# A change to a kernel

A Trainium2 kernel in Tile for eight cores. Each change is traced through the code before it is run; then its result is given, and at the end why.

## The inputs

From the reference program:

~~~python
kernel_name = 'mk_decoder_postln_d1_seqx_r8_92580d'
~~~

The reference program's inputs, by name, type and shape, before any split over the cores:

~~~text
x: bfloat16 [32, 56, 128]
ctx_1024: bfloat16 [32, 1500, 128]
L0_attn_w_qkv: bfloat16 [128, 384]
L0_attn_proj_matrix: bfloat16 [16, 8, 32]
L0_attn_w_out: bfloat16 [128, 128]
L0_attn_b_out: bfloat16 [128]
L0_xattn_Wq: bfloat16 [128, 128]
L0_xattn_bq: bfloat16 [128]
L0_xattn_Wk: bfloat16 [128, 128]
L0_xattn_bk: bfloat16 [128]
L0_xattn_Wv: bfloat16 [128, 128]
L0_xattn_bv: bfloat16 [128]
L0_xattn_Wo: bfloat16 [128, 128]
L0_xattn_bo: bfloat16 [128]
L0_ffn_W1: bfloat16 [128, 512]
L0_ffn_b1: bfloat16 [512]
L0_ffn_quantum_phases: bfloat16 [512]
L0_ffn_quantum_weights_real: bfloat16 [512]
L0_ffn_quantum_weights_imag: bfloat16 [512]
L0_ffn_W2: bfloat16 [512, 128]
L0_ffn_b2: bfloat16 [128]
~~~

## The kernel

This version passes the check below.

~~~python
import contextlib
import numpy as np
import ml_dtypes
import concourse.bass as bass
from concourse import mybir
BF = mybir.dt.bfloat16
F32 = mybir.dt.float32
ACT = mybir.ActivationFunctionType
ALU = mybir.AluOpType
ENG = mybir.EngineType
NQ = 56
NB = 4
KC = 125
NC = 12
EPS = 1e-5
MAGIC = 12582912.0
TWO_PI = float(2.0 * np.pi)
SCALE = float(1.0 / np.sqrt(8.0))
def input_shard_spec():
    core = ("core_a", "core_b", "hbm")
    return {"x": (core, None, None), "ctx_1024": (core, None, None)}
def _constants():
    p = np.arange(128)[:, None]
    ident = np.eye(128)
    kvmask = (p // 32 == (np.arange(32)[None] // 8)).astype(np.float32)
    pmask = (p // 8 == np.arange(16)[None]).astype(np.float32)
    eps = np.float32(1e-8)
    parts = []
    for _ in range(3):
        h = np.float32(ml_dtypes.bfloat16(eps))
        parts.append(h)
        eps = np.float32(eps - h)
    zep = np.zeros((128, 32))
    zep[0:3] = np.array(parts)[:, None]
    return np.concatenate([ident, kvmask, pmask, zep], 1).astype(ml_dtypes.bfloat16)
def kernel(tc, ins, outs):
    nc = tc.nc
    out = outs[0]
    x, ctx = ins["x"], ins["ctx_1024"]
    ca = nc.inline_tensor(_constants(), name="masks")
    with contextlib.ExitStack() as es:
        one = es.enter_context(tc.tile_pool(name="one", bufs=1))
        wk = es.enter_context(tc.tile_pool(name="wk", bufs=3))
        pp = es.enter_context(tc.tile_pool(name="pp", bufs=5))
        ps_o = es.enter_context(tc.tile_pool(name="ps_o", bufs=1, space=bass.MemoryType.PSUM))
        ps_m = es.enter_context(tc.tile_pool(name="ps_m", bufs=3, space=bass.MemoryType.PSUM))
        head = es.enter_context(contextlib.ExitStack())
        ps_h = head.enter_context(tc.tile_pool(name="ps_h", bufs=4, space=bass.MemoryType.PSUM))
        es.enter_context(tc.manual_schedule(engines={ENG.PE, ENG.Activation, ENG.DVE, ENG.Pool, ENG.SP}))
        tiles = []
        def mtile(shape, dtype, tag, name):
            tiles.append(name)
            return ps_m.tile(shape, dtype, tag=tag, name=name)
        def mm(o, l, r, start=True, stop=True, **kw):
            return nc.tensor.matmul(o, l, r, start=start, stop=stop, skip_group_check=True, **kw)
        def mmc(o, l, r, start=True, stop=True):
            m = l.shape[-1]
            for j in range(0, m, 32):
                e = min(j + 32, m)
                mm(o[j:e], l[:, j:e], r, start, stop)
        def vcopy(o, i):
            return nc.vector.tensor_copy(out=o, in_=i)
        def acopy(o, i):
            return nc.scalar.copy(out=o, in_=i)
        def flat(t):
            return t.rearrange("p a b -> p (a b)")
        xt = one.tile([128, 2, 128], BF, name="xt")
        nc.vector.memset(xt[:], 0.0)
        xv = x.rearrange("(a b) n d -> b n a d", b=2)
        csa = one.tile([128, 208], BF, name="csa")
        ident, kvmask, pmask = csa[:, 0:128], csa[:, 128:160], csa[:, 160:176]
        zep = csa[:, 176:208]
        wqkv = one.tile([128, 384], BF, name="wqkv")
        proj = one.tile([128, 32], BF, name="proj")
        wraw = one.tile([128, 4, 128], BF, name="wraw")
        wkraw = wraw[:, 3, :]
        wout = one.tile([128, 128], BF, name="wout")
        w1 = one.tile([128, 512], BF, name="w1")
        w2 = one.tile([128, 4, 128], BF, name="w2")
        rows = one.tile([32, 128], BF, name="rows")
        brow = one.tile([128, 3, 128], BF, name="brow")
        b1row = one.tile([128, 512], BF, name="b1row")
        nc.vector.memset(rows[:], 0.0)
        nc.vector.memset(brow[:], 0.0)
        KEY = [0, 0, 0, 4]
        cT = [one.tile([128, 1504], BF, name=f"cT{b}") for b in range(NB)]
        wT = one.tile([128, 2, 128], BF, name="wT")
        wvT, woT = (wT[:, i, :] for i in range(2))
        wkh = one.tile([128, 16, 128], BF, name="wkh")
        wqk = one.tile([128, 16, 128], BF, name="wqk")
        bqb = one.tile([128, NQ], BF, name="bqb")
        cq = one.tile([128, 16], F32, name="cq")
        vv = [one.tile([128, NC, 8, 32], BF, name=f"vv{b}") for b in range(NB)]
        va = [one.tile([128, 4, 64], BF, name=f"va{b}") for b in range(NB)]
        def rows_of(b):
            return slice(64 * (b % 2), 64 * (b % 2) + NQ)
        crows = ctx.rearrange("b k d -> (b k) d")
        def load_ctx(b, lo, hi):
            r = 1500 * b - KEY[b]
            nc.sync.dma_start_transpose(out=cT[b][:, lo:hi], in_=crows[r + lo:r + hi])
        def load_w(e, i, n):
            e.dma_start(out=wraw[:, i, :], in_=ins["L0_xattn_" + n][:, :])
        nc.scalar.preload_act_table_set("natural_log_exp_and_others")
        nc.sync.dma_start(out=csa[:], in_=ca[:, :])
        nc.sync.dma_start(out=xt[0:NQ], in_=xv[0])
        nc.sync.dma_start(out=xt[64:64 + NQ], in_=xv[1])
        nc.gpsimd.dma_start(out=proj[:], in_=ins["L0_attn_proj_matrix"].rearrange("h d f -> (h d) f"))
        nc.sync.dma_start(out=wqkv[:], in_=ins["L0_attn_w_qkv"][:, :])
        load_w(nc.gpsimd, 3, "Wk")
        load_w(nc.gpsimd, 0, "Wv")
        load_w(nc.gpsimd, 1, "Wq")
        nc.gpsimd.dma_start(out=brow[0:1, 0, :], in_=ins["L0_attn_b_out"][None, :])
        nc.gpsimd.dma_start(out=rows[0:1, :], in_=ins["L0_xattn_bq"][None, :])
        load_ctx(0, 0, 752)
        load_ctx(0, 752, 1504)
        nc.sync.dma_start(out=wout[:], in_=ins["L0_attn_w_out"][:, :])
        nc.sync.dma_start(out=rows[1:2, :], in_=ins["L0_xattn_bv"][None, :])
        for i, n in enumerate(("quantum_phases", "quantum_weights_real", "quantum_weights_imag")):
            nc.sync.dma_start(out=rows[4 + 4 * i:8 + 4 * i, :], in_=ins["L0_ffn_" + n].rearrange("(c p) -> c p", p=128))
        load_ctx(1, 0, 1504)
        load_w(nc.sync, 2, "Wo")
        load_ctx(2, 0, 1504)
        load_ctx(3, 0, 1504)
        nc.sync.dma_start(out=brow[0:1, 1, :], in_=ins["L0_xattn_bo"][None, :])
        nc.sync.dma_start(out=brow[0:1, 2, :], in_=ins["L0_ffn_b2"][None, :])
        for g in range(4):
            hs = slice(4 * g, 4 * g + 4)
            nc.gpsimd.tensor_tensor(out=wkh[:, hs], in0=wkraw.unsqueeze(1).broadcast_to([128, 4, 128]),
                                    in1=pmask[:, hs].unsqueeze(2).broadcast_to([128, 4, 128]), op=ALU.mult)
        for b in range(4):
            nc.gpsimd.memset(vv[b][:, :, :, 16:32], 1.0)
        for b in (2, 3):
            nc.gpsimd.memset(va[b][:], 0.0)
            nc.gpsimd.memset(va[b][rows_of(b), :, 32:64], 1.0)
        nc.gpsimd.memset(b1row[:], 0.0)
        mhalf = one.tile([128, 1], F32, name="mhalf")
        nc.vector.memset(mhalf[:], -0.5)
        epsc = one.tile([128, 1], F32, name="epsc")
        nc.vector.memset(epsc[:], EPS)
        ones = one.tile([128, 128], BF, name="ones")
        nc.vector.memset(ones[:], 1.0)
        for b in range(2):
            nc.vector.memset(va[b][:], 0.0)
            nc.vector.memset(va[b][rows_of(b), :, 32:64], 1.0)
        x1b = one.tile([128, 2, 128], BF, name="x1b")
        x2b = one.tile([128, 2, 128], BF, name="x2b")
        x2T = one.tile([128, 2, 128], BF, name="x2T")
        frac = one.tile([128, 2, 4, 128], F32, name="frac")
        ob = one.tile([128, 2, 128], BF, name="ob")
        mine = one.tile([128, 2, 128], BF, name="mine")
        last = one.tile([128, 128], BF, name="last")
        got = one.tile([128, 8, 256], BF, name="got")
        gotl = one.tile([128, 8, 128], BF, name="gotl")
        nc.vector.memset(x1b[:], 0.0)
        pbd = one.tile([128, 16, 32], BF, name="pbd")
        vecs = one.tile([128, 32], F32, name="vecs")
        qbd = [one.tile([128, 16, NQ], BF, name=f"qbd{b}") for b in range(NB)]
        def rstd_of(mv, sl, on_act, name):
            rs = wk.tile([128, 1], F32, tag="rs", name="rs" + name)
            if on_act:
                nc.scalar.activation(out=rs[sl], in_=mv[sl, 1:2], func=ACT.Ln, bias=epsc[sl])
                nc.scalar.activation(out=rs[sl], in_=rs[sl], func=ACT.Exp, scale=-0.5)
            else:
                nc.gpsimd.tensor_scalar(out=rs[sl], in0=mv[sl, 1:2], scalar1=EPS, scalar2=None, op0=ALU.add)
                nc.gpsimd.tensor_tensor(out=rs[sl], in0=rs[sl], in1=mhalf[sl], op=ALU.pow)
            return rs
        def stats(r, sl, name):
            st = wk.tile([128, 6], F32, tag="st", name="st" + name)
            mv = wk.tile([128, 2], F32, tag="mv", name="mv" + name)
            nc.vector.bn_stats(out=st[sl], in_=r)
            nc.vector.bn_aggr(out=mv[sl], in_=st[sl])
            return mv
        def normed(o, py, sl, mv, rs):
            nc.vector.tensor_scalar(out=o, in0=py, scalar1=mv[sl, 0:1], scalar2=rs[sl], op0=ALU.subtract, op1=ALU.mult)
        def transpose(o, i, col):
            k, m = i.shape[0], i.shape[-1]
            idn = ident[0:k, 0:k] if k == 128 or i.base_partition() == 0 else ident[64:64 + k, 64:64 + k]
            if not col:
                return nc.tensor.transpose(o, i, idn)
            for j in range(0, m, 32):
                e = min(j + 32, m)
                nc.tensor.transpose(o[j:e], i[:, j:e], idn)
        def query(b, first, tile, tag):
            pg = []
            if first:
                for u in range(2):
                    pg.append(tile([128, 8, NQ], F32, tag=tag, name="pg"))
                    for h in range(8):
                        mm(pg[u][:, h, :], wkh[:, 8 * u + h, :], bqb[:], h == 0, False)
            x1T = yield
            for u in range(2):
                hs = slice(8 * u, 8 * u + 8)
                if first:
                    for h in range(8):
                        mm(pg[u][:, h, :], wqk[:, 8 * u + h, :], x1T, False, True)
                    (acopy if u else vcopy)(qbd[b][:, hs], pg[u][:])
                else:
                    p = tile([128, 8, NQ], F32, tag=tag, name="pg")
                    for h in range(8):
                        mmc(p[:, h, :], wqk[:, 8 * u + h, :], x1T)
                    nc.vector.tensor_tensor(out=qbd[b][:, hs], in0=p[:], in1=cq[:, hs].unsqueeze(2).broadcast_to([128, 8, NQ]),
                                            op=ALU.add)
                yield
        qf = [one.tile([128, 4, 128], BF, name=f"qf{a}") for a in range(2)]
        kfs = [None, None]
        def features(a, first):
            t_ = (lambda o, i: nc.tensor.transpose(o, i, ident)) if first else (lambda o, i: transpose(o, i, True))
            m_ = mm if first else mmc
            tile, tag = (ps_h.tile, "h") if first else (mtile, "m")
            px = tile([128, 128], BF, tag=tag, name="px")
            t_(px[:], xt[:, a, :])
            xT = wk.tile([128, 128], BF, tag="xT", name="xT")
            vcopy(xT[:], px[:])
            yield 70, 150, 0
            pq = tile([128, 2, 128], F32, tag=tag, name="pq")
            m_(pq[:, 0, :], wqkv[:, 128:256], xT[:])
            m_(pq[:, 1, :], wqkv[:, 0:128], xT[:])
            pv = tile([128, 128], F32, tag=tag, name="pv")
            m_(pv[:], xT[:], wqkv[:, 256:384])
            kqT = wk.tile([128, 2, 128], BF, tag="kqT", name="kqT")
            cp = acopy if first else vcopy
            cp(kqT[:], pq[:])
            for b in (2 * a, 2 * a + 1):
                s = rows_of(b)
                cp(va[b][s, :, 0:32], pv[s].rearrange("p (c j) -> p c j", c=4))
            yield 200, 750, 0
            ke = wk.tile([128, 512], BF, tag="ke", name="ke")
            kr = wk.tile([128, 512], BF, tag="kr", name="kr")
            qe = wk.tile([128, 4, 128], BF, tag="qe", name="qe")
            if first:
                pk = [ps_h.tile([128, 256], F32, tag="h", name="pk") for i in range(2)]
                for i in range(2):
                    mm(pk[i][:], kqT[:, 0, :], flat(pbd[:, 8 * i:8 * i + 8, :]))
            else:
                pk = tile([128, 512], F32, tag=tag, name="pk")
                m_(pk[:], kqT[:, 0, :], flat(pbd[:]))
                nc.scalar.activation(out=ke[:], in_=pk[:], func=ACT.Exp)
                yield 260, 0, 1500
                nc.vector.tensor_scalar(out=ke[:], in0=ke[:], scalar1=1.0, scalar2=None, op0=ALU.min)
                nc.vector.scalar_tensor_tensor(out=kr[:], in0=pk[:], scalar=1.0, in1=ke[:], op0=ALU.add, op1=ALU.max)
            pf = tile([128, 4, 128], F32, tag=tag, name="pf")
            for c in range(4):
                m_(pf[:, c, :], flat(pbd[:, 4 * c:4 * c + 4, :]), kqT[:, 1, :])
            if first:
                for i in range(2):
                    ci, cj = slice(256 * i, 256 * i + 256), slice(256 - 256 * i, 512 - 256 * i)
                    nc.scalar.activation(out=ke[:, ci], in_=pk[i][:], func=ACT.Exp)
                    nc.vector.tensor_scalar(out=kr[:, cj], in0=pk[1 - i][:], scalar1=0.0, scalar2=None, op0=ALU.max)
                nc.vector.tensor_scalar(out=ke[:], in0=ke[:], scalar1=1.0, scalar2=None, op0=ALU.min)
            nc.scalar.activation(out=qe[:], in_=pf[:], func=ACT.Exp)
            kfs[a] = (ke, kr) if first else (kr,)
            yield 270, 950, 600
            nc.vector.tensor_scalar(out=qe[:], in0=qe[:], scalar1=1.0, scalar2=None, op0=ALU.min)
            for w in ((slice(0, 64), slice(64, 128)) if first else (slice(0, 128),)):
                nc.vector.scalar_tensor_tensor(out=qf[a][:, :, w], in0=pf[:, :, w], scalar=1.0, in1=qe[:, :, w],
                                               op0=ALU.add, op1=ALU.max)
                yield 0, 950, 0
        def attend(b, first):
            a, h, sl = b // 2, 64 * (b % 2), rows_of(b)
            w = sl
            tile, tag = (ps_h.tile, "h") if first else (mtile, "m")
            m_ = mm if first else mmc
            pkv = tile([128, 8, 32], F32, tag=tag, name="pkv")
            for c in range(4):
                for i, f in enumerate(kfs[a]):
                    m_(flat(pkv[:, 2 * c:2 * c + 2, :]), f[:, 128 * c:128 * c + 128], va[b][:, c, :],
                       i == 0 and (not first or c == 0), i == len(kfs[a]) - 1)
            km = wk.tile([128, 8, 32], BF, tag="kvm", name="kvm")
            nc.vector.tensor_tensor(out=km[:], in0=pkv[:], in1=kvmask.unsqueeze(1).broadcast_to([128, 8, 32]),
                                    op=ALU.mult)
            yield 140, 340, 0
            pa = tile([128, 2, NQ], F32, tag=tag, name="pa")
            for c in range(4):
                mm(pa[32 * c:32 * c + 32, 1, :], zep, ones[:, 0:NQ], True, False)
            for t in (1, 0):
                for c in range(4):
                    mm(pa[32 * c:32 * c + 32, t, :], km[:, 2 * c + t, :], qf[a][:, c, w], False, True)
            zr = wk.tile([128, NQ], F32, tag="zr", name="zr")
            nc.vector.reciprocal(out=zr[:], in_=pa[:, 1, :])
            aT = wk.tile([128, NQ], BF, tag="aT", name="aT")
            nc.vector.tensor_tensor(out=aT[:], in0=pa[:, 0, :], in1=zr[:], op=ALU.mult)
            if first:
                py = tile([128, 128], F32, tag=tag, name="py")
                m_(py[sl], ones[:, 0:NQ], brow[:, 0, :], True, False)
                m_(py[sl], ident[:, sl], xt[:, a, :], False, False)
            yield 110, 680, 0
            if not first:
                py = tile([128, 128], F32, tag=tag, name="py")
                m_(py[sl], ones[:, 0:NQ], brow[:, 0, :], True, False)
                m_(py[sl], ident[:, sl], xt[:, a, :], False, False)
            m_(py[sl], aT[:], wout[:], False, True)
            mv = stats(py[sl], sl, "a")
            rs = rstd_of(mv, sl, first, "a")
            if not first:
                yield 210, 400, 850
            normed(x1b[sl, a, :], py[sl], sl, mv, rs)
            yield 0, 320, 0
            q = query(b, first, tile, tag)
            next(q)
            if first:
                yield
            pt = tile([128, 128], BF, tag=tag, name="pt")
            if first:
                nc.tensor.transpose(pt[:, sl], x1b[sl, a, :], ident[sl, sl])
            else:
                transpose(pt[:], x1b[:, a, :], True)
            x1T = wk.tile([128, NQ], BF, tag="x1T", name="x1T")
            vcopy(x1T[:], pt[:, sl])
            yield 70, 100, 0
            q.send(x1T[:])
            if not first:
                yield
            next(q)
            yield
        def keys(b, c):
            return cT[b][:, KEY[b] + KC * c:KEY[b] + KC * c + KC]
        def values(b, first):
            for g in range(3):
                p = mtile([128, 4, 128], F32, tag="m", name="pvv")
                for c in range(4):
                    (mm if first else mmc)(p[:KC, c, :], keys(b, 4 * g + c), wvT)
                (acopy if first else vcopy)(vv[b][:KC, 4 * g:4 * g + 4, :, 0:16],
                                            p[:KC].rearrange("k c (g d) -> k c g d", d=16))
                yield 270, 600, 0
        turnb = one.tile([128, 4, NQ], F32, name="turnb")
        def after(b, po, last):
            a, h, sl = b // 2, 64 * (b % 2), rows_of(b)
            col = not last
            oc = wk.tile([128, 4, NQ], BF, tag="oc", name="oc")
            vcopy(flat(oc[:]), po[:])
            yield 0, 350, 0
            pot = mtile([128, 4, 4, 32], BF, tag="m", name="pot")
            for i in range(4):
                transpose(pot[sl, 2 * (i % 2) + i // 2].rearrange("p a b -> p (a b)"), oc[:, i, :], col)
            rec = wk.tile([128, 4, 4], F32, tag="rec", name="rec")
            nc.vector.reciprocal(out=rec[sl], in_=pot[sl, :, :, 16])
            o5 = ob[sl, a, :].rearrange("p (r j s d) -> p r j s d", r=2, j=4, s=2)
            for s in range(2):
                nc.vector.tensor_tensor(out=o5[:, :, :, s, :], in0=pot[sl, 2 * s:2 * s + 2, :, 8 * s:8 * s + 8],
                                        in1=rec[sl, 2 * s:2 * s + 2].unsqueeze(3).broadcast_to([NQ, 2, 4, 8]), op=ALU.mult)
            yield 270, 700, 0
            pt = mtile([128, 128], BF, tag="m", name="pto")
            if last:
                nc.tensor.transpose(pt[:, sl], ob[sl, a, :], ident[sl, sl])
            else:
                transpose(pt[:], ob[:, a, :], True)
            oT = wk.tile([128, NQ], BF, tag="oT", name="oT")
            nc.vector.tensor_scalar(out=oT[:], in0=pt[:, sl], scalar1=vecs[:, 1:2], scalar2=None, op0=ALU.add)
            yield 70, 200, 0
            py = mtile([128, 128], F32, tag="m", name="pyx")
            m_ = mmc if col else mm
            m_(py[sl], ones[:, 0:NQ], brow[:, 1, :], True, False)
            m_(py[sl], ident[:, sl], x1b[:, a, :], False, False)
            m_(py[sl], oT[:], woT, False, True)
            mv = stats(py[sl], sl, "b")
            rs = rstd_of(mv, sl, False, "b")
            yield 210, 400, 850
            normed(x2b[sl, a, :], py[sl], sl, mv, rs)
            yield 0, 320, 0
            pt = mtile([128, 128], BF, tag="m", name="ptx")
            if last:
                nc.tensor.transpose(pt[:, sl], x2b[sl, a, :], ident[sl, sl])
            else:
                transpose(pt[:], x2b[:, a, :], True)
            vcopy(x2T[:, a, sl], pt[:, sl])
            yield 70, 100, 0
            ph = mtile([128, 4, NQ], F32, tag="m", name="ph")
            for c in range(4):
                cs = slice(128 * c, 128 * c + 128)
                m_(ph[:, c, :], b1row[:, cs], ones[:, 0:NQ], True, False)
                m_(ph[:, c, :], w1[:, cs], x2T[:, a, sl], False, True)
            t = wk.tile([128, 4, NQ], F32, tag="t", name="t")
            n = wk.tile([128, 4, NQ], F32, tag="n", name="n")
            e = nc.vector if last else nc.gpsimd
            nc.vector.scalar_tensor_tensor(out=t[:], in0=ph[:], scalar=0.1 / TWO_PI, in1=turnb[:], op0=ALU.mult, op1=ALU.add)
            e.tensor_scalar(out=n[:], in0=t[:], scalar1=MAGIC, scalar2=MAGIC, op0=ALU.add, op1=ALU.subtract)
            e.tensor_tensor(out=frac[:, a, :, sl], in0=t[:], in1=n[:], op=ALU.subtract)
            yield 260, 350, 0
        turn = one.tile([128, 4], F32, name="turn")
        tmp = one.tile([128, 4], F32, name="tmp")
        sc = one.tile([128, 2, 4], F32, name="sc")
        def phases():
            p = nc.gpsimd
            p.tensor_scalar(out=turn[:], in0=vecs[:, 4:8], scalar1=1.0 / TWO_PI, scalar2=None, op0=ALU.mult)
            p.tensor_scalar(out=tmp[:], in0=turn[:], scalar1=MAGIC, scalar2=MAGIC, op0=ALU.add, op1=ALU.subtract)
            p.tensor_tensor(out=sc[:, 0, :], in0=turn[:], in1=tmp[:], op=ALU.subtract)
            p.tensor_scalar(out=sc[:, 1, :], in0=sc[:, 0, :], scalar1=0.25, scalar2=None, op0=ALU.add)
            p.tensor_copy(out=turnb[:], in_=sc[:, 0, :].unsqueeze(2).broadcast_to([128, 4, NQ]))
            p.tensor_scalar(out=tmp[:], in0=sc[:, 1, :], scalar1=MAGIC, scalar2=MAGIC, op0=ALU.add, op1=ALU.subtract)
            p.tensor_tensor(out=sc[:, 1, :], in0=sc[:, 1, :], in1=tmp[:], op=ALU.subtract)
        def load_vecs():
            pv = mtile([128, 32], BF, tag="m", name="pvec")
            nc.tensor.transpose(pv[:], rows[:], ident[0:32, 0:32])
            vcopy(vecs[:], pv[:])
        junk = ps_o.tile([128, 224], F32, tag="o", name="junk")
        def warm(n):
            for _ in range(n):
                mm(junk[:, 0:64], ones[:], ones[:, 0:64])
        def products(g):
            p = ps_h.tile([128, 4, 128], F32, tag="h", name="pqk")
            mm(flat(p[:]), wraw[:, 1, :], flat(wkh[:, 4 * g:4 * g + 4]))
            acopy(wqk[:, 4 * g:4 * g + 4], p[:])
        f0, s0, s1 = features(0, True), attend(0, True), attend(1, False)
        v0 = values(0, True)
        warm(40)
        next(f0)
        for i in range(2):
            hs = slice(8 * i, 8 * i + 8)
            nc.vector.tensor_tensor(
                out=pbd[:, hs], in0=proj[:].unsqueeze(1).broadcast_to([128, 8, 32]),
                in1=pmask[:, hs].unsqueeze(2).broadcast_to([128, 8, 32]), op=ALU.mult)
        warm(9)
        next(f0)
        warm(9)
        next(f0)
        pw = mtile([128, 128], BF, tag="m", name="pw")
        nc.tensor.transpose(pw[:], wraw[:, 0, :], ident)
        acopy(wvT, pw[:])
        products(0)
        products(1)
        next(f0)
        next(s0)
        next(f0)
        products(2)
        next(s0)
        products(3)
        next(v0)
        load_vecs()
        vcopy(bqb[:], vecs[:, 0:1].broadcast_to([128, NQ]))
        next(s0)
        next(s0)
        next(v0)
        next(v0)
        warm(12)
        next(s0)
        warm(8)
        next(s0)
        pw = mtile([128, 128], BF, tag="m", name="pwo")
        nc.tensor.transpose(pw[:], wraw[:, 2, :], ident)
        vcopy(woT, pw[:])
        pw = mtile([128, 16], F32, tag="m", name="pcq")
        for h in range(16):
            mm(pw[:, h:h + 1], wkh[:, h, :], bqb[:, 0:1])
        vcopy(cq[:], pw[:])
        phases()
        head.close()
        main = es.enter_context(contextlib.ExitStack())
        ps_s = main.enter_context(tc.tile_pool(name="ps_s", bufs=2, space=bass.MemoryType.PSUM, reuse_waits="tile"))
        AV_, S_, E_ = 120, 460, 800
        FEATURES = [(70, 150, 0, 1), (200, 750, 0, 2), (260, 0, 0, 1, 478), (270, 800, 0, 1, 478), (0, 820, 0, 0)]
        ATTEND = [(140, 340, 0, 1), (110, 680, 0, 1), (210, 400, 900, 1), (0, 320, 0, 0), (70, 100, 0, 1),
                  (230, 540, 0, 1), (230, 540, 0, 1)]
        VALUES = [(270, 600, 0, 1)] * 3
        AFTER = [(0, 350, 0, 0), (270, 700, 0, 1), (70, 200, 0, 1), (210, 400, 900, 1), (0, 320, 0, 0), (70, 100, 0, 1),
                 (260, 320, 0, 1)]
        side = []
        clock = {"pe": 0, "dve": 0, "act": 0, "start": 0}
        free = [0, 0, 0]
        FAR = 10 ** 9
        def add(g, costs, dls, ready=0):
            side.append({"g": g, "c": list(costs), "d": list(dls), "t": ready, "held": []})
        def begin(e):
            t = max(clock["pe"], e["t"])
            n = e["c"][0][3]
            return max(t, sorted(free)[n - 1]) if n else t
        def part(e):
            t = begin(e)
            p, d, late, n = e["c"][0][:4]
            act = e["c"][0][4] if len(e["c"][0]) > 4 else 0
            next(e["g"], None)
            e["c"].pop(0)
            e["d"].pop(0)
            if p:
                clock["pe"] = t + p
            done = t + p
            if d:
                done = clock["dve"] = max(clock["dve"], t + (p + 190 if p else 0)) + d
            for k in e["held"]:
                free[k] = done
            e["held"] = []
            if act:
                done = clock["act"] = max(clock["act"], t + p + 190) + act
            for _ in range(n):
                k = min(range(3), key=lambda j: free[j])
                free[k] = FAR if late or act else done
                if late or act:
                    e["held"].append(k)
            e["t"] = done + 150 + late
            if not e["c"]:
                next(e["g"], None)
                side.remove(e)
        def step():
            clock["start"] = max(clock["act"], clock["pe"] + 190)
            clock["act"] = clock["start"] + E_
            clock["pe"] += AV_
            while True:
                end = max(clock["act"], clock["start"] + E_) - 190 - S_ + 40
                able = [e for e in side if begin(e) + e["c"][0][0] <= end]
                if not able:
                    break
                part(min(able, key=lambda e: e["d"][0]))
        def scores(prev):
            clock["pe"] = max(clock["pe"], prev + 60) + S_
        def finish(i):
            while True:
                due = [e for e in side if e["d"][0] <= i]
                if not due:
                    break
                part(min(due, key=lambda e: begin(e)))
        def by(last, n, gap=1.0):
            return [last - gap * (n - 1 - i) for i in range(n)]
        def both(f, *more):
            yield from f
            for m in more:
                add(*m, clock["dve"])
        def clears():
            for t in (ob, x2b):
                nc.vector.memset(t[:], 0.0)
            yield
            for h in (NQ, 64 + NQ):
                nc.vector.memset(x2T[:, :, h:h + 8], 0.0)
                nc.vector.memset(frac[:, :, :, h:h + 8], 0.0)
            yield
            for t in (mine, last):
                nc.vector.memset(t[:], 0.0)
            yield
        nc.sync.dma_start(out=b1row[0:1, :], in_=ins["L0_ffn_b1"][None, :])
        nc.sync.dma_start(out=w1[:], in_=ins["L0_ffn_W1"][:, :])
        nc.sync.dma_start(out=w2[:], in_=ins["L0_ffn_W2"].rearrange("(c p) d -> p c d", p=128))
        add(s1, ATTEND, by(11, 7))
        add(values(1, False), VALUES, (13, 17, 21))
        add(clears(), [(0, 300, 0, 0)] * 3, (11, 12, 20))
        add(both(features(1, False), (attend(2, False), ATTEND, by(22, 7, 1.3)), (attend(3, False), ATTEND, by(34, 7, 1.5))),
            FEATURES, by(12, 5))
        add(values(2, False), VALUES, (25, 29, 33))
        add(values(3, False), VALUES, (37, 41, 45))
        pend = []
        cur = [None]
        def flush():
            b, c, pt_ = pend.pop(0)
            if c == 0:
                cur[0] = ps_o.tile([128, 224], F32, tag="o", name=f"po{b}")
            po = cur[0]
            for r in range(2):
                for j in range(4):
                    g = 4 * r + j
                    mm(po[32 * j:32 * j + 32, 112 * r:112 * r + 112], vv[b][:KC, c, g, :], pt_[:KC, 112 * g:112 * g + 112],
                       c == 0 and r == 0, c == NC - 1)
            if c == NC - 1 and b < NB - 1:
                g = after(b, po, False)
                add(g, AFTER, by(12 * b + 26, 7, 1.5), clock["pe"] + 190)
        for b in range(NB):
            for c in range(NC):
                finish(12 * b + c)
                s = ps_s.tile([128, 2, 512], F32, tag="s", name="s")
                pb = pp.tile([128, 896], BF, tag="p", name="p")
                for u in range(2):
                    mmc(s[:KC, u, 0:448], keys(b, c), flat(qbd[b][:, 8 * u:8 * u + 8]))
                scores(clock["start"])
                nc.scalar.activation(out=pb[:KC].rearrange("p (u k) -> p u k", u=2), in_=s[:KC, :, 0:448],
                                     func=ACT.Exp, scale=SCALE)
                pend.append((b, c, pb))
                if len(pend) > 2:
                    flush()
                step()
        while pend:
            flush()
        finish(1000)
        main.close()
        cc = es.enter_context(tc.collective(replica_groups=[list(range(8))], shared_outs=[got[:], gotl[:]], sems=2))
        ps_t = es.enter_context(tc.tile_pool(name="ps_t", bufs=4, space=bass.MemoryType.PSUM, reuse_waits="tile"))
        sn = one.tile([128, 2, 4], F32, name="sn")
        av = one.tile([128, 4], F32, name="av")
        dA = one.tile([128, 4, 128], BF, name="dA")
        sb = one.tile([128, 2, 4, 128], BF, name="sb")
        wr, wi = vecs[:, 8:12], vecs[:, 12:16]
        def amplitudes():
            p = nc.gpsimd
            nc.scalar.activation(out=sn[:], in_=sc[:], func=ACT.Sin, scale=TWO_PI)
            p.tensor_tensor(out=av[:], in0=sn[:, 1, :], in1=wr, op=ALU.mult)
            p.tensor_tensor(out=tmp[:], in0=sn[:, 0, :], in1=wi, op=ALU.mult)
            p.tensor_tensor(out=av[:], in0=av[:], in1=tmp[:], op=ALU.add)
            p.tensor_tensor(out=av[:], in0=av[:], in1=wi, op=ALU.mult)
            p.tensor_scalar(out=av[:], in0=av[:], scalar1=0.1, scalar2=None, op0=ALU.mult)
        def sines(a, w):
            nc.scalar.activation(out=sb[:, a, :, w], in_=frac[:, a, :, w], func=ACT.Sin, scale=TWO_PI)
        def ffn(a, w, o):
            n = w.stop - w.start
            pz = ps_t.tile([128, 4, n], F32, tag="t", name="pz")
            for c in range(4):
                cs = slice(128 * c, 128 * c + 128)
                mm(pz[:, c, :], b1row[:, cs], ones[:, 0:n], c == 0, False)
                mm(pz[:, c, :], w1[:, cs], x2T[:, a, w], False, False)
            for c in range(4):
                mm(pz[:, c, :], dA[:, c, :], sb[:, a, c, w], False, True)
            ab = wk.tile([128, 4, 128], BF, tag="ab", name="ab")
            nc.scalar.activation(out=ab[:, :, 0:n], in_=pz[:], func=ACT.Relu)
            yield
            py = mtile([128, 128], F32, tag="m", name="pyf")
            mm(py[w], ones[:, 0:n], brow[:, 2, :], True, False)
            mm(py[w], ident[:, w], x2b[:, a, :], False, False)
            for c in range(4):
                mm(py[w], ab[:, c, 0:n], w2[:, c, :], False, c == 3)
            mv = stats(py[w], w, "c")
            rs = rstd_of(mv, w, False, "c")
            yield
            normed(o, py[w], w, mv, rs)
            yield
        def send(o, i, sem):
            inc = cc.remote_dma_broadcast_einops(o, i, remote_sem=sem, repeat="R p f -> S p R f")
            cc.wait_inc(sem, inc, acquire=[o])
        ov = out.rearrange("(r a b) n d -> b a n r d", a=2, b=2)
        def store(b, i):
            nc.sync.dma_start(out=ov[b % 2, b // 2], in_=i)
        g3 = after(3, cur[0], True)
        f0, f2 = ffn(0, slice(0, 128), mine[:, 0, :]), ffn(1, slice(0, 64), mine[0:64, 1, :])
        f3 = ffn(1, slice(64, 128), last[64:128, :])
        next(g3)
        amplitudes()
        sines(0, slice(0, 128))
        sines(1, slice(0, 64))
        next(g3)
        for c in range(4):
            nc.scalar.activation(out=dA[:, c, :], in_=ident, func=ACT.Copy, scale=av[:, c:c + 1])
        next(g3)
        next(g3)
        next(f0)
        next(f2)
        next(g3)
        next(g3)
        next(g3)
        sines(1, slice(64, 128))
        next(f0)
        next(f2)
        next(f3)
        next(f0)
        next(f2)
        send(got[:], flat(mine[:]), cc.sems[0])
        next(f3)
        for b in range(3):
            store(b, got[rows_of(b), :, 128 * (b // 2):128 * (b // 2) + 128])
        next(f3)
        send(gotl[:], last[:], cc.sems[1])
        store(3, gotl[rows_of(3)])
~~~

## The check

Each version is built for the chip and then run in the instruction-level simulator with its race detector on. The run must end, and the outputs must be finite and agree with the reference within bounds. A version can fail by a data race, a semaphore race, a deadlock, NaN or inf, wrong values, a read of memory that it has not written, or a refusal by the build. The simulator fills memory that was never written with NaN and refuses most reads of bytes that still belong to an earlier tile. Tile gives a tile its slot at its first write; tiles of one tag take their slots in the order in which the code first writes them, while other ready work may be reordered; a deadlock over slots is found when the kernel is built.

## Change 1, to the kernel above

~~~diff
--- before.py
+++ after.py
@@ -323,6 +323,8 @@
                                             p[:KC].rearrange("k c (g d) -> k c g d", d=16))
                 yield 270, 600, 0
         turnb = one.tile([128, 4, NQ], F32, name="turnb")
+        recs = one.tile([128, NB, 4, 4], F32, name="recs")
+        nc.gpsimd.memset(recs[:], 1.0)
         def after(b, po, last):
             a, h, sl = b // 2, 64 * (b % 2), rows_of(b)
             col = not last
@@ -332,7 +334,7 @@
             pot = mtile([128, 4, 4, 32], BF, tag="m", name="pot")
             for i in range(4):
                 transpose(pot[sl, 2 * (i % 2) + i // 2].rearrange("p a b -> p (a b)"), oc[:, i, :], col)
-            rec = wk.tile([128, 4, 4], F32, tag="rec", name="rec")
+            rec = recs[:, b]
             nc.vector.reciprocal(out=rec[sl], in_=pot[sl, :, :, 16])
             o5 = ob[sl, a, :].rearrange("p (r j s d) -> p r j s d", r=2, j=4, s=2)
             for s in range(2):
@@ -376,6 +378,53 @@
             e.tensor_scalar(out=n[:], in0=t[:], scalar1=MAGIC, scalar2=MAGIC, op0=ALU.add, op1=ALU.subtract)
             e.tensor_tensor(out=frac[:, a, :, sl], in0=t[:], in1=n[:], op=ALU.subtract)
             yield 260, 350, 0
+        def count(bs, name):
+            n, r = 16 * len(bs), recs[:, bs[0]:bs[0] + len(bs)].rearrange("p a b c -> p (a b c)")
+            cl = one.tile([128, n], F32, name="cl" + name)
+            good = one.tile([128, n], BF, name="good" + name)
+            nc.vector.tensor_scalar(out=cl[:], in0=r, scalar1=1e25, scalar2=1e-25, op0=ALU.min, op1=ALU.max)
+            nc.vector.tensor_tensor(out=good[:], in0=cl[:], in1=r, op=ALU.is_equal)
+            pc = mtile([128, n], F32, tag="m", name="pc" + name)
+            mm(pc[0:1, :], ones[:, 0:1], good[:])
+            fl = one.tile([1, 1], mybir.dt.int32, name="fl" + name)
+            nc.vector.tensor_reduce(out=fl[:], in_=pc[0:1, :], axis=mybir.AxisListType.X, op=ALU.min)
+            return fl
+        pbm = one.tile([128, 896], BF, name="pbm")
+        def with_max(b):
+            mx = wk.tile([NQ, 16, 3], F32, tag="mx", name="mx")
+            for h in range(16):
+                for g in range(3):
+                    p = mtile([128, 512], F32, tag="m", name="pmx")
+                    k = KEY[b] + 500 * g
+                    mm(p[:NQ, 0:500], qbd[b][:, h, :], cT[b][:, k:k + 500])
+                    nc.vector.tensor_reduce(out=mx[:, h, g:g + 1], in_=p[:NQ, 0:500], axis=mybir.AxisListType.X, op=ALU.max)
+            m = wk.tile([NQ, 16], F32, tag="mxs", name="mxs")
+            nc.vector.tensor_reduce(out=m[:], in_=mx[:], axis=mybir.AxisListType.X, op=ALU.max)
+            neg = wk.tile([16, KC], BF, tag="neg", name="neg")
+            nc.vector.memset(neg[:], -1.0)
+            parts = []
+            for i in range(2):
+                mb = wk.tile([NQ, 16], BF, tag="mb", name="mb")
+                vcopy(mb[:], m[:])
+                if i == 0:
+                    nc.vector.tensor_tensor(out=m[:], in0=m[:], in1=mb[:], op=ALU.subtract)
+                pt = mtile([128, NQ], BF, tag="m", name="pmt")
+                nc.tensor.transpose(pt[0:16, :], mb[:], ident[0:NQ, 0:NQ])
+                bd = wk.tile([16, 16, NQ], BF, tag="bd", name="bd")
+                nc.vector.tensor_tensor(out=bd[:], in0=pt[0:16, :].unsqueeze(1).broadcast_to([16, 16, NQ]),
+                                        in1=ident[0:16, 0:16].unsqueeze(2).broadcast_to([16, 16, NQ]), op=ALU.mult)
+                parts.append(bd)
+            po = mtile([128, 224], F32, tag="m", name="pom")
+            for c in range(NC):
+                for u in range(2):
+                    p = mtile([128, 448], F32, tag="m", name="psm")
+                    mm(p[:KC, :], keys(b, c), flat(qbd[b][:, 8 * u:8 * u + 8]), True, False)
+                    for i, bd in enumerate(parts):
+                        mm(p[:KC, :], neg[:], flat(bd[:, 8 * u:8 * u + 8]), False, i == 1)
+                    nc.scalar.activation(out=pbm[:KC, 448 * u:448 * u + 448], in_=p[:KC, :], func=ACT.Exp, scale=SCALE)
+                products_av(b, c, po, pbm)
+            for _ in after(b, po, True):
+                pass
         turn = one.tile([128, 4], F32, name="turn")
         tmp = one.tile([128, 4], F32, name="tmp")
         sc = one.tile([128, 2, 4], F32, name="sc")
@@ -536,16 +585,18 @@
         add(values(3, False), VALUES, (37, 41, 45))
         pend = []
         cur = [None]
+        def products_av(b, c, po, pt_):
+            for r in range(2):
+                for j in range(4):
+                    g = 4 * r + j
+                    mm(po[32 * j:32 * j + 32, 112 * r:112 * r + 112], vv[b][:KC, c, g, :], pt_[:KC, 112 * g:112 * g + 112],
+                       c == 0 and r == 0, c == NC - 1)
         def flush():
             b, c, pt_ = pend.pop(0)
             if c == 0:
                 cur[0] = ps_o.tile([128, 224], F32, tag="o", name=f"po{b}")
             po = cur[0]
-            for r in range(2):
-                for j in range(4):
-                    g = 4 * r + j
-                    mm(po[32 * j:32 * j + 32, 112 * r:112 * r + 112], vv[b][:KC, c, g, :], pt_[:KC, 112 * g:112 * g + 112],
-                       c == 0 and r == 0, c == NC - 1)
+            products_av(b, c, po, pt_)
             if c == NC - 1 and b < NB - 1:
                 g = after(b, po, False)
                 add(g, AFTER, by(12 * b + 26, 7, 1.5), clock["pe"] + 190)
@@ -563,9 +614,14 @@
                 if len(pend) > 2:
                     flush()
                 step()
+        finish(1000)
+        fl = count([0, 1, 2], "a")
+        rv = nc.values_load(fl[0:1, 0:1], min_val=0, max_val=128)
+        with tc.If(rv < 128):
+            for b in range(3):
+                with_max(b)
         while pend:
             flush()
-        finish(1000)
         main.close()
         cc = es.enter_context(tc.collective(replica_groups=[list(range(8))], shared_outs=[got[:], gotl[:]], sems=2))
         ps_t = es.enter_context(tc.tile_pool(name="ps_t", bufs=4, space=bass.MemoryType.PSUM, reuse_waits="tile"))
@@ -623,12 +679,18 @@
         for c in range(4):
             nc.scalar.activation(out=dA[:, c, :], in_=ident, func=ACT.Copy, scale=av[:, c:c + 1])
         next(g3)
+        fl = count([3], "b")
         next(g3)
         next(f0)
         next(f2)
         next(g3)
         next(g3)
         next(g3)
+        rv = nc.values_load(fl[0:1, 0:1], min_val=0, max_val=128)
+        with tc.If(rv < 128):
+            nc.scalar.preload_act_table_set("natural_log_exp_and_others")
+            with_max(3)
+            nc.scalar.preload_act_table_set("trig_and_small")
         sines(1, slice(64, 128))
         next(f0)
         next(f2)
~~~

### Trace

1. The diff, hunk by hunk.
 - `recs` [128,4,4,4] F32 in pool `one`, filled with 1.0 by GpSimd.
 - `rec` becomes `recs[:, b]`; wk tag "rec" disappears.
 - `count` is new: `cl`, `good`, `fl` in `one`, and PSUM tile `pc` of tag "m".
 - `pbm` and `with_max` are new: wk tags mx, mxs, neg, mb, bd, and PSUM tiles pmx, pmt, pom, psm of tag "m".
 - `products_av` is lifted out of `flush`.
 - `finish(1000)` moves above the final flushes; a count over batches 0 to 2, a `values_load` and a `tc.If` follow.
 - A count over batch 3 goes after the third `next(g3)`. A second `values_load` and If go after the seventh, with two table preloads.

2. Who writes every byte of `recs` before `count` reads it? `nc.gpsimd.memset(recs[:], 1.0)` covers all 128 partitions and 64 floats. `nc.vector.reciprocal(out=rec[sl], ...)` then overwrites 56 partitions of one batch: 0..55 for even b, 64..119 for odd. Partitions outside keep 1.0. The Pool write followed by the DVE write is a tracked dependency on one tile. `rec[sl, 2*s:2*s+2]` is [56,2,4], unsqueezed and broadcast to [56,2,4,8] as before. No unwritten byte reaches the reader.

3. Are the four batches' slices disjoint in time? With the old tag of three buffers each batch had its own tile; now batch b owns 16 floats at offset 16b. `count([0,1,2])` reads floats 0..47 and `count([3])` reads 48..63. The rearrange merges contiguous dimensions. No overlap arises.

4. Do all of batches 0 to 2 have their reciprocals by the first count? `after(2, ...)` is added when (2,11) is flushed. Flushing lags two chunks, so that is during b=3, around c=1. `finish(1000)` then drains every entry with a deadline up to 1000; by(12*2+26,7,1.5) ends at 50. The second part of each `after`, which holds the reciprocal, is therefore traced before `count`. `side` is empty when the If begins.

5. Does moving `finish` ahead of the flushes break the last batch? Two entries of `pend` remain, (3,10) and (3,11). Their `pb` tiles sit in a pool of five, and `po3` stays in ps_o's one slot. No new `p` tile or "o" tile is requested meanwhile. The drained parts need only "m" slots, whose users do not depend on po3. The later flush has `b < NB - 1` false, so no side work is added after the drain. `products_av` carries the same start condition, `c == 0 and r == 0`, so the bank's bits behave as before.

6. Legality of `count`. `tensor_scalar` takes min with 1e25 and max with 1e-25, both normal fp32 values, SBUF to SBUF. `is_equal` writes 1.0 or 0.0 in bf16. The matmul has lhsT `ones[:, 0:1]` (K=128, M=1), rhs `good` [128,48] and output `pc[0:1, :]`: 192 bytes of one bank, start set. `tensor_reduce` min reads PSUM fp32 along X and writes int32 [1,1] in SBUF. A min is not an accumulating sum, and values up to 128 are exact. The SBUF inputs start at partition 0 throughout, so the quadrant rule for two Vector inputs does not apply.

7. What value does the condition get? The denominator sums 1500 exponentials; with ordinary scores its reciprocal lies far inside [1e-25, 1e25]. Clamping then returns the same bits, so every column of `good` sums to 128, the min is 128, and `rv < 128` is false. That agrees with `max_val=128`. The If bodies are expected to be skipped, yet they are still built, so their legality counts.

8. Scores of `with_max`. For h=0,g=0: lhsT `qbd[b][:, 0, :]` [128,56], rhs `cT[b][:, k:k+500]`, output 500 floats = 2000 bytes, one bank. Last trip, b=3, g=2: k = 4+1000 = 1004, end 1504, exactly cT's width. `mx` is [56,16,3] reduced to [56,16].

9. Maxima. `mb` [56,16] bf16 is transposed against a 56x56 identity to `pt[0:16, :]`, bf16 PSUM, matching dtype, even run. `bd` multiplies one PSUM input by an SBUF mask; one PSUM tensor input is legal under the Trainium skill's PSUM page. The flattened half of `bd` is [16,448], `neg` is [16,125], so the output is [125,448], matching `p[:KC, :]`. The second part holds the remainder of m after bf16 rounding, so the pair subtracts the maximum. Signs and shapes agree.

10. Does `with_max` exhaust three "m" slots? `pom` holds one from its first matmul until `vcopy(flat(oc[:]), po[:])`. Each `psm` is freed by its Exp, and there are two other slots, so 24 of them rotate. `after` then takes `pot` as pom is released. Slots come from a free pool, so pom's long life does not block. In wk, two `bd` of three buffers are live and one `neg`; the next batch takes further slots. At the second If, the live PSUM tiles of f0 and f2 are `pz` in ps_t, not tag "m", and g3 is finished. No cycle over slots.

11. Inside the If, the `ob` and `x2b` transposes of `after(b, po, True)` use identities by base partition: 0 for b=0,2 and 64 for b=1,3, with `ident[sl, sl]`. It rewrites `ob`, `x2b`, `x2T`, `frac` for rows of b only. `sines` for batches 0 to 2 come after the first If; `sines(1, slice(64, 128))` comes after the second. f0 and f2 have read only x2T columns other than batch 3's.

12. The activation tables. The first If uses Exp under the set already loaded for the loop. The second preloads the exp set, then "trig_and_small" before the Sin. The ScalarE page of the Trainium skill says a wrong set gives wrong values silently; the closing preload keeps both branches in agreement. Whether that name resolves is not visible in the printed lines.

13. Second count: it follows the third `next(g3)`; the reciprocal is in the second. `pc` is one short-lived "m" tile before `pyx`. The If joins all engines on a value from `fl`; its wait comes from the tracked write by `tensor_reduce`. A mixed K=128 / K=16 accumulation into `psm` is on the untaken path.

14. Weighing: no fault is found on the executed path. The riskiest new access is the full-partition read of `recs`, closed by `nc.gpsimd.memset(recs[:], 1.0)`. What remains is the builder's handling of `tc.If` under manual scheduling and of the set name, neither shown to fail. The forecast is a pass.

Verdict before the run: it passes the check (chance of passing: 72 in 100).

### Result

The version passed the check.

## Why change 1 passed

A near version deadlocked:

~~~text
concourse.bass_interp.DeadlockException: Deadlock detected!
Tile pbm_2429 (needed by I-2265, BassTileConditionalBlock from kernel.py::620) is waiting for a slot of tag 'p' of pool 'pp' (bufs=5); only 2 of that tag's slots are held (by p_2206, p_2225), but this control-flow block can't start until as many are free as its body uses.
If the tiles on a line above must be live at the same time, raise bufs= for their tag or give some of them another tag.
Core 0, ins I-3568, InstMatmult from kernel.py::55 deadlocked waiting for instruction I-2265, BassTileConditionalBlock from kernel.py::620 to start in instruction I-3568
[cut]
~~~

From that version to this one:

~~~diff
--- before.py
+++ after.py
@@ -390,4 +390,5 @@
             nc.vector.tensor_reduce(out=fl[:], in_=pc[0:1, :], axis=mybir.AxisListType.X, op=ALU.min)
             return fl
+        pbm = one.tile([128, 896], BF, name="pbm")
         def with_max(b):
             mx = wk.tile([NQ, 16, 3], F32, tag="mx", name="mx")
@@ -416,5 +417,4 @@
             po = mtile([128, 224], F32, tag="m", name="pom")
             for c in range(NC):
-                pb = pp.tile([128, 896], BF, tag="p", name="pbm")
                 for u in range(2):
                     p = mtile([128, 448], F32, tag="m", name="psm")
@@ -422,6 +422,6 @@
                     for i, bd in enumerate(parts):
                         mm(p[:KC, :], neg[:], flat(bd[:, 8 * u:8 * u + 8]), False, i == 1)
-                    nc.scalar.activation(out=pb[:KC, 448 * u:448 * u + 448], in_=p[:KC, :], func=ACT.Exp, scale=SCALE)
-                products_av(b, c, po, pb)
+                    nc.scalar.activation(out=pbm[:KC, 448 * u:448 * u + 448], in_=p[:KC, :], func=ACT.Exp, scale=SCALE)
+                products_av(b, c, po, pbm)
             for _ in after(b, po, True):
                 pass
~~~

The change could most easily have broken at the first `tc.If`. Two probability tiles are still in `pend` there, because `while pend:` flushes them only after the block, so two of the five slots of tag 'p' stay held.

The near version took `pb = pp.tile([128, 896], BF, tag="p", name="pbm")` inside `with_max`: 12 times per batch, 36 for three batches. The message states the rule: a control-flow block starts only when as many slots are free as its body uses. Three were free; the body likely counted for all five. The holders `p_2206` and `p_2225` are likely the `pend` tiles. Their release needs the `products_av` matmuls behind the block, and I-3568, a matmul, waited for I-2265. That closes the cycle, whatever the condition's value would be.

Here `pbm = one.tile([128, 896], BF, name="pbm")` is a tile of pool `one`, so the body asks for no 'p' slot. Both 448-column halves are written before `products_av` reads them.

The same entry rule applies to tag "m", of which the body uses up to three. `finish(1000)` before the count drains the side work at the first If; at the second, g3 has done its seven parts and f0 and f2 hold no "m" tile: their `pz` is in `ps_t` and last read by the Relu before the block, and the `ab` tiles they carry across it are of a `wk` tag that the body does not use.

On a chip. No chip run of this version is shown, and a pass in the simulator leaves that open.

The trace in hindsight. The forecast was right. Step 5 came closest to the deciding point: two `pend` entries in a pool of five and "No new `p` tile or "o" tile is requested meanwhile", which holds because of `pbm`. It did not state the block's entry rule. Step 10 tested rotation inside the body, and slots held on entry only for PSUM at the second If. Step 14 names `recs` as the riskiest access; the near run shows it was the slots of tag 'p'.

Two steps are inexact. Step 5 says that the drained parts need only "m" slots, while the last part of `after` also takes `t` and `n` from `wk`. Step 10 calls `pz` live at the second If, while its last reader, the Relu, is traced before that block. Recounted: 24 `psm` tiles, column end 1504, deadline 50, 192 bytes.

Step 12 left the set name open and step 13 assumed how the If joins engines; the pass settles that both build. Step 7's ordinary scores rest on inputs not printed. Whether a body ran is not printed; its numerics are not shown by this result.

To carry over. When a `tc.If` is inserted between the writing of pooled tiles and their last readers, count per tag the slots held across the block by tiles that its body does not use against those its body uses, at most `bufs`; the whole body's need must be free of those other tiles before it starts, even if it would be skipped.
